# A change to a kernel

A Trainium2 kernel in Tile for eight cores. Each change is traced through the code before it is run; then its result is given, and at the end why.

## The inputs

From the reference program:

~~~python
kernel_name = 'mk_adj_resnorm_d2_adj_r2_e39ee8'
~~~

The reference program's inputs, by name, type and shape, before any split over the cores:

~~~text
x: bfloat16 [4096, 128]
adj: bfloat16 [4096, 4096]
L0_gnn_d_list: bfloat16 [3, 4096]
L0_gnn_weight: bfloat16 [128, 128]
L0_gnn_filt: bfloat16 [3, 4096]
L0_gnn_bias: bfloat16 [128]
L1_gnn_W_in: bfloat16 [128, 128]
L1_gnn_W_out: bfloat16 [128, 128]
~~~

## The kernel

This version passes the check below.

~~~python
import concourse.bass as bass
from concourse import mybir
from concourse.masks import make_identity
F32 = mybir.dt.float32
BF = mybir.dt.bfloat16
ACTF = mybir.ActivationFunctionType
ALU = mybir.AluOpType
AX = mybir.AxisListType
ET = mybir.EngineType
GROUPS = [list(range(8))]
EPS = 1e-5
def input_shard_spec():
    return {}
def kernel(tc, ins, outs):
    nc = tc.nc
    x, adj = ins["x"], ins["adj"]
    w0, wi, wo = ins["L0_gnn_weight"], ins["L1_gnn_W_in"], ins["L1_gnn_W_out"]
    dl, fl, bias = ins["L0_gnn_d_list"], ins["L0_gnn_filt"], ins["L0_gnn_bias"]
    out = outs[0]
    adj_own = adj.rearrange("(q c b a e) j -> c q b a e j", q=4, c=8, b=2, a=32, e=2)
    x_own = x.rearrange("(q c b a e) f -> c q a b (e f)", q=4, c=8, b=2, a=32, e=2)
    x_all = x.rearrange("(q w a e) f -> q a w (e f)", q=4, w=16, a=32, e=2)
    dl_own = dl.rearrange("r (q c s) -> c (r q) s", q=4, c=8)
    fl_own = fl.rearrange("r (q c s) -> c (r q) s", q=4, c=8)
    out_v = out.rearrange("(q c b a e) f -> b e q a c f", q=4, c=8, b=2, a=32, e=2)
    with (
        tc.sbuf_pool(name="sb", bufs=1) as sb,
        tc.sbuf_pool(name="tmp", bufs=3) as tmp,
        tc.psum_pool(name="ps", bufs=1) as ps,
    ):
        def bank(n, shape=(128, 512), dt=F32):
            return ps.tile(list(shape), dt, name=f"bank{n}", tag=f"bank{n}")
        L = [sb.tile([128, 4, 1024], BF, name=f"L{k}") for k in range(4)]
        AT = sb.tile([128, 16, 16, 32], F32, name="AT")
        AN = sb.tile([128, 4, 4096], BF, name="AN")
        X = sb.tile([128, 16, 258], BF, name="X")
        XO = sb.tile([128, 4, 128], BF, name="XO")
        Tm = [sb.tile([128, 128], BF, name=f"Tm{k}") for k in range(4)]
        Tall = [sb.tile([128, 8, 128], BF, name=f"Tall{k}") for k in range(4)]
        X1b = sb.tile([128, 4, 130], BF, name="X1b")
        X1f = sb.tile([128, 4, 128], F32, name="X1f")
        X1T = sb.tile([128, 4, 128], BF, name="X1T")
        Ym = [sb.tile([128, 2, 128], BF, name=f"Ym{h}") for h in range(2)]
        Yall = [sb.tile([128, 8, 2, 128], BF, name=f"Yall{h}") for h in range(2)]
        Qp = [sb.tile([128, 8, 130], BF, name=f"Qp{q}") for q in range(4)]
        Qall = [sb.tile([128, 8, 130], BF, name=f"Qall{q}") for q in range(4)]
        QT = sb.tile([128, 4, 4, 32], BF, name="QT")
        Y1 = sb.tile([128, 4, 128], F32, name="Y1")
        W0 = sb.tile([128, 128], BF, name="W0")
        WI = sb.tile([128, 128], BF, name="WI")
        WO = sb.tile([128, 128], BF, name="WO")
        BI = sb.tile([1, 128], BF, name="BI")
        ones1 = sb.tile([1, 128], BF, name="ones1")
        ones12 = sb.tile([12, 1], F32, name="ones12")
        ident = sb.tile([128, 128], BF, name="ident")
        D = sb.tile([12, 128], BF, name="D")
        FL = sb.tile([12, 128], BF, name="FL")
        V = sb.tile([12, 128], F32, name="V")
        V2 = sb.tile([12, 2, 2, 4, 32], F32, name="V2")
        M4 = sb.tile([12, 4], F32, name="M4")
        S = sb.tile([128, 4], F32, name="S")
        G = [sb.tile([128, 256], BF, name=f"G{h}") for h in range(2)]
        rdeg = sb.tile([128, 4], F32, name="rdeg")
        Fm = [sb.tile([128, 128], BF, name=f"Fm{k}") for k in range(4)]
        Fall = [sb.tile([128, 8, 128], BF, name=f"Fall{k}") for k in range(4)]
        eps = sb.tile([128, 1], F32, name="eps")
        dmy = sb.tile([128, 1], F32, name="dmy")
        ATb = AT[:].rearrange("p w k c -> p w (k c)").bitcast(BF).rearrange("p w (i e) -> p w e i", e=2)
        def recip_deg(dst, deg, n):
            z = tmp.tile([128, n], F32, name="z")
            g = tmp.tile([128, n], F32, name="g")
            nc.vector.tensor_scalar(out=z[:], in0=deg, scalar1=0.0, scalar2=None, op0=ALU.is_le)
            nc.vector.scalar_tensor_tensor(out=g[:], in0=deg, scalar=0.0, in1=z[:], op0=ALU.max, op1=ALU.add)
            nc.vector.reciprocal(out=dst, in_=g[:])
        def normalize_stats(srcs):
            n = len(srcs)
            st = tmp.tile([128, n, 6], F32, name="st")
            mv = tmp.tile([128, n, 2], F32, name="mv")
            sd = tmp.tile([128, n], F32, name="sd")
            rs = tmp.tile([128, n], F32, name="rs")
            for m, src in enumerate(srcs):
                nc.vector.bn_stats(out=st[:, m, :], in_=src)
            for m in range(n):
                nc.vector.bn_aggr(out=mv[:, m, :], in_=st[:, m, :])
            nc.scalar.activation(out=sd[:], in_=mv[:, :, 1], func=ACTF.Sqrt, bias=eps[:])
            nc.vector.reciprocal(out=rs[:], in_=sd[:])
            return mv, rs
        with (
            tc.manual_schedule(engines={ET.PE, ET.DVE, ET.Activation, ET.SP, ET.Pool}),
            tc.collective(
                replica_groups=GROUPS,
                shared_outs=[t[:] for t in (*Tall, *Yall, *Qall, *Fall)],
                sems=14,
            ) as cc,
        ):
            sems = cc.sems
            n_sent = [0]
            def send(dst, src, **pattern):
                sem = sems[n_sent[0]]
                n_sent[0] += 1
                inc = cc.remote_dma_broadcast_einops(dst[:], src, remote_sem=sem, **pattern)
                cc.wait_inc(sem, inc, acquire=[dst[:]])
            for q in range(4):
                nc.scalar.dma_start(out=X[32 * q : 32 * q + 32, :, 1:257], in_=x_all[q])
            pid_s = nc.sync.partition_id()
            for k in range(4):
                parts = 2 if k == 3 else 1
                n = 1024 // parts
                for j0 in range(0, 1024, n):
                    for q in range(4):
                        nc.sync.dma_start(
                            out=L[k][32 * q : 32 * q + 32, :, j0 : j0 + n],
                            in_=adj_own[
                                bass.ds(pid_s, 1), :, k // 2, :, k % 2, 1024 * q + j0 : 1024 * q + j0 + n
                            ].rearrange("o q a j -> a (o q) j"),
                        )
            pid_g = nc.gpsimd.partition_id()
            nc.gpsimd.dma_start(out=D[:], in_=dl_own[bass.ds(pid_g, 1)].rearrange("o r s -> (o r) s"))
            nc.gpsimd.dma_start(out=FL[:], in_=fl_own[bass.ds(pid_g, 1)].rearrange("o r s -> (o r) s"))
            make_identity(nc, ident[:])
            for q in range(4):
                nc.gpsimd.dma_start(
                    out=XO[32 * q : 32 * q + 32, :, :].rearrange("p (b e) f -> p b (e f)", b=2),
                    in_=x_own[bass.ds(pid_g, 1), q].rearrange("o a b f -> (o a) b f"),
                )
            nc.gpsimd.dma_start(out=W0[:], in_=w0[:, :])
            nc.gpsimd.dma_start(out=BI[:], in_=bias[:].unsqueeze(0))
            nc.gpsimd.dma_start(out=WI[:], in_=wi[:, :])
            nc.gpsimd.dma_start(out=WO[:], in_=wo[:, :])
            for h in range(2):
                for b in range(2):
                    for q in range(4):
                        nc.sync.dma_start(
                            out=AN[32 * q : 32 * q + 32, 2 * b : 2 * b + 2, 2048 * h : 2048 * h + 2048],
                            in_=adj_own[bass.ds(pid_s, 1), q, b, :, :, 2048 * h : 2048 * h + 2048].rearrange(
                                "o a e j -> (o a) e j"
                            ),
                        )
            nc.vector.memset(X[:, :, 0:1], 1.0)
            nc.vector.memset(X[:, :, 257:258], 1.0)
            nc.vector.memset(eps[:], EPS)
            nc.vector.memset(ones1[:], 1.0)
            nc.vector.memset(ones12[:], 1.0)
            nc.vector.memset(X1b[:, :, 128:130], 1.0)
            for q in range(4):
                nc.vector.memset(Qp[q][:, :, 129:130], 0.0)
            nc.scalar.activation(out=dmy[:], in_=eps[:], func=ACTF.Sqrt, bias=eps[:])
            nc.vector.tensor_tensor(out=V[:], in0=D[:], in1=D[:], op=ALU.mult)
            nc.vector.tensor_tensor(out=V[:], in0=V[:], in1=FL[:], op=ALU.mult)
            nc.vector.tensor_reduce(
                out=M4[:], in_=ident[0:12, 0:12].rearrange("p (r q) -> p q r", r=3), axis=AX.X, op=ALU.add
            )
            for q in range(4):
                nc.vector.tensor_scalar(
                    out=V2[:, :, :, q, :],
                    in0=V[:].rearrange("p (b a e) -> p b e a", b=2, e=2),
                    scalar1=M4[:, q : q + 1],
                    scalar2=None,
                    op0=ALU.mult,
                )
            sps = bank(3, (128, 4))
            for k in range(4):
                nc.tensor.matmul(
                    sps[:, k : k + 1],
                    lhsT=V2[:, k // 2, k % 2].rearrange("p q a -> p (q a)"),
                    rhs=ones12[:],
                    start=True,
                    stop=True,
                )
            nc.vector.tensor_copy(out=S[:], in_=sps[:])
            ups = [bank(2, (128, 256)), bank(4, (128, 256))]
            n_mm = [0, 0]
            def pass2(k, lo, hi):
                h = lo // 256
                for c in range(8):
                    nc.tensor.matmul(
                        ups[h][:, lo - 256 * h : hi - 256 * h],
                        lhsT=Tall[k][:, c, :],
                        rhs=ATb[:, 2 * c + k // 2, k % 2, lo:hi],
                        start=(n_mm[h] == 0),
                        stop=(k == 3 and c == 7),
                        skip_group_check=True,
                    )
                    n_mm[h] += 1
            for k in range(4):
                for wq in range(4):
                    nc.vector.transpose(
                        out=AT[:, 4 * wq : 4 * wq + 4, 4 * k : 4 * k + 4, :].rearrange("p w k c -> p k w c"),
                        in_=L[k][:, :, 256 * wq : 256 * wq + 256]
                        .bitcast(F32)
                        .rearrange("p q (w a) -> p q w a", a=32),
                    )
                acc = bank(k % 2)
                for w in range(16):
                    for e in range(2):
                        nc.tensor.matmul(
                            acc[:, e : e + 129],
                            lhsT=ATb[:, w, e, 128 * k : 128 * k + 128],
                            rhs=X[:, w, 129 * e : 129 * e + 129],
                            skip_group_check=True,
                            start=(w == 0 and e == 0),
                            stop=(w == 15 and e == 1),
                        )
                nc.scalar.activation(out=Tm[k][:], in_=acc[:, 1:129], func=ACTF.Copy, scale=S[:, k : k + 1])
                send(Tall[k], Tm[k][:], repeat="R p f -> S p R f")
                dg = tmp.tile([128, 1], F32, name="dg")
                nc.vector.tensor_reduce(
                    out=dg[:],
                    in_=acc[:, 0:258].rearrange("p (t s) -> p s t", s=129)[:, 0, :],
                    axis=AX.X,
                    op=ALU.add,
                )
                recip_deg(rdeg[:, k : k + 1], dg[:], 1)
                if k == 1:
                    pass2(0, 0, 256)
                elif k == 2:
                    pass2(1, 0, 256)
                    pass2(0, 256, 384)
                    pass2(1, 256, 384)
                elif k == 3:
                    pass2(0, 384, 512)
                    pass2(1, 384, 512)
                    pass2(2, 0, 256)
                    pass2(2, 256, 512)
            zps = [bank(3, (128, 2, 128)), bank(5, (128, 2, 128))]
            for h in range(2):
                nc.tensor.matmul(
                    zps[h][:].rearrange("p k f -> p (k f)"),
                    lhsT=ident[:],
                    rhs=XO[:, 2 * h : 2 * h + 2, :].rearrange("p k f -> p (k f)"),
                    start=True,
                    stop=False,
                    skip_group_check=True,
                )
                for m in range(2):
                    nc.tensor.matmul(
                        zps[h][:, m, :], lhsT=ones1[:], rhs=BI[:], start=False, stop=False, skip_group_check=True
                    )
            for h in range(2):
                pass2(3, 256 * h, 256 * h + 256)
            for h in range(2):
                nc.scalar.copy(out=G[h][:], in_=ups[h][:])
                for m in range(2):
                    nc.tensor.matmul(
                        zps[h][:, m, :],
                        lhsT=G[h][:, 128 * m : 128 * m + 128],
                        rhs=W0[:],
                        start=False,
                        stop=True,
                        skip_group_check=True,
                    )
            def p3out_bank(n):
                return bank(n, (128, 3, 129))
            def p3out(tile, q, c0, k, start):
                for c in range(c0, min(c0 + 3, 8)):
                    nc.tensor.matmul(
                        tile[:, c - c0, :],
                        lhsT=AN[:, k, 1024 * q + 128 * c : 1024 * q + 128 * c + 128],
                        rhs=X1b[:, k, 0:129],
                        start=start and c == c0,
                        stop=(k == 3),
                        skip_group_check=True,
                    )
            def p3out_evac(tile, q, c0, eng):
                n = min(3, 8 - c0)
                if eng is nc.scalar:
                    nc.scalar.copy(out=Qp[q][:, c0 : c0 + n, 0:129], in_=tile[:, 0:n, :])
                else:
                    nc.vector.tensor_copy(out=Qp[q][:, c0 : c0 + n, 0:129], in_=tile[:, 0:n, :])
            h0 = {}
            tps = {}
            for h in range(2):
                mv, rs = normalize_stats([zps[h][:, m, :] for m in range(2)])
                nmr = tmp.tile([128, 2], F32, name="nmr")
                for m in range(2):
                    nc.vector.tensor_scalar(
                        out=X1b[:, 2 * h + m, 0:128],
                        in0=zps[h][:, m, :],
                        scalar1=mv[:, m, 0:1],
                        scalar2=rs[:, m : m + 1],
                        op0=ALU.subtract,
                        op1=ALU.mult,
                    )
                nc.vector.scalar_tensor_tensor(
                    out=nmr[:], in0=mv[:, :, 0], scalar=-1.0, in1=rs[:], op0=ALU.mult, op1=ALU.mult
                )
                for m in range(2):
                    nc.scalar.activation(
                        out=X1f[:, 2 * h + m, :],
                        in_=zps[h][:, m, :],
                        func=ACTF.Identity,
                        scale=rs[:, m : m + 1],
                        bias=nmr[:, m : m + 1],
                    )
                if h == 0:
                    for i, (q, c0) in enumerate((q, c0) for q in range(2) for c0 in (0, 3, 6)):
                        h0[q, c0] = p3out_bank((6, 7, 0, 1, 2, 4)[i])
                for k in (2 * h, 2 * h + 1):
                    for (q, c0), t in h0.items():
                        p3out(t, q, c0, k, start=(k == 0))
                tp = bank(3 + 2 * h, (128, 2, 128), BF)
                for m in range(2):
                    nc.tensor.transpose(tp[:, m, :], X1b[:, 2 * h + m, 0:128], ident[:])
                nc.scalar.copy(out=X1T[:, 2 * h : 2 * h + 2, :], in_=tp[:])
                yp = bank(3 + 2 * h, (128, 2, 128))
                for m in range(2):
                    nc.tensor.matmul(yp[:, m, :], lhsT=X1T[:, 2 * h + m, :], rhs=WI[:], start=True, stop=True)
                nc.scalar.copy(out=Ym[h][:], in_=yp[:])
                send(Yall[h], Ym[h][:], repeat="R p k f -> S p R k f")
            for q in range(2):
                for c0 in (0, 3, 6):
                    p3out_evac(h0[q, c0], q, c0, nc.vector if c0 == 3 else nc.scalar)
                send(Qall[q], Qp[q][:], rearrange="R p S f -> S p R f")
            for q in range(2, 4):
                for i, c0 in enumerate((0, 3, 6)):
                    t = p3out_bank((6, 7, 0, 1, 2, 4)[3 * (q - 2) + i])
                    for k in range(4):
                        p3out(t, q, c0, k, start=(k == 0))
                    p3out_evac(t, q, c0, nc.vector if c0 == 3 else nc.scalar)
                send(Qall[q], Qp[q][:], rearrange="R p S f -> S p R f")
            accs = {}
            def p3in(k):
                accs[k] = bank((3, 5, 6, 7)[k], (128, 128))
                n = 0
                for k2 in range(4):
                    for c in range(8):
                        nc.tensor.matmul(
                            accs[k][:],
                            lhsT=ATb[:, 2 * c + k2 // 2, k2 % 2, 128 * k : 128 * k + 128],
                            rhs=Yall[k2 // 2][:, c, k2 % 2, :],
                            start=(n == 0),
                            stop=(n == 31),
                        )
                        n += 1
            def qsum(q):
                qs = tmp.tile([128, 129], F32, name="qs")
                qn = tmp.tile([128, 128], BF, name="qn")
                rc = tmp.tile([128, 1], F32, name="rc")
                nc.vector.tensor_reduce(
                    out=qs[:], in_=Qall[q][:, :, 0:129].rearrange("p r f -> p f r"), axis=AX.X, op=ALU.add
                )
                recip_deg(rc[:], qs[:, 128:129], 1)
                nc.vector.tensor_scalar(out=qn[:], in0=qs[:, 0:128], scalar1=rc[:], scalar2=None, op0=ALU.mult)
                return qn
            def qtrans(q, qn):
                tq = bank((0, 1, 2, 4)[q], (128, 128), BF)
                nc.tensor.transpose(tq[:], qn[:], ident[:])
                nc.scalar.copy(
                    out=QT[:, :, q, :].rearrange("f (b e) a -> f b e a", b=2),
                    in_=tq[:].rearrange("f (b a e) -> f b e a", b=2, e=2),
                )
            p3in(0)
            p3in(1)
            qn = [qsum(q) for q in range(2)]
            for q in range(2):
                qtrans(q, qn[q])
            p3in(2)
            qn += [qsum(q) for q in range(2, 4)]
            for q in range(2, 4):
                qtrans(q, qn[q])
            for h in range(2):
                op = bank(0 + h, (128, 2, 128))
                for m in range(2):
                    k = 2 * h + m
                    nc.tensor.matmul(
                        op[:, m, :], lhsT=QT[:, k].rearrange("f q a -> f (q a)"), rhs=WO[:], start=True, stop=True
                    )
                nc.vector.tensor_tensor(
                    out=Y1[:, 2 * h : 2 * h + 2, :], in0=op[:], in1=X1f[:, 2 * h : 2 * h + 2, :], op=ALU.add
                )
            p3in(3)
            for k in range(4):
                y = tmp.tile([128, 128], F32, name="y")
                nc.vector.scalar_tensor_tensor(
                    out=y[:], in0=accs[k][:], scalar=rdeg[:, k : k + 1], in1=Y1[:, k, :], op0=ALU.mult, op1=ALU.add
                )
                mv, rs = normalize_stats([y[:]])
                nc.vector.tensor_scalar(
                    out=Fm[k][:],
                    in0=y[:],
                    scalar1=mv[:, 0, 0:1],
                    scalar2=rs[:],
                    op0=ALU.subtract,
                    op1=ALU.mult,
                )
                send(Fall[k], Fm[k][:], repeat="R p f -> S p R f")
            for k in range(4):
                for q in range(4):
                    (nc.sync if q % 2 else nc.scalar).dma_start(
                        out=out_v[k // 2, k % 2, q], in_=Fall[k][32 * q : 32 * q + 32, :, :]
                    )
~~~

## The check

Each version is built for the chip and then run in the instruction-level simulator with its race detector on. The run must end, and the outputs must be finite and agree with the reference within bounds. A version can fail by a data race, a semaphore race, a deadlock, NaN or inf, wrong values, a read of memory that it has not written, or a refusal by the build. The simulator fills memory that was never written with NaN and refuses most reads of bytes that still belong to an earlier tile. Tile gives a tile its slot at its first write; tiles of one tag take their slots in the order in which the code first writes them, while other ready work may be reordered; a deadlock over slots is found when the kernel is built.

## Change 1, to the kernel above

~~~diff
--- before.py
+++ after.py
@@ -22,7 +22,7 @@
     x_all = x.rearrange("(q w a e) f -> q a w (e f)", q=4, w=16, a=32, e=2)
     dl_own = dl.rearrange("r (q c s) -> c (r q) s", q=4, c=8)
     fl_own = fl.rearrange("r (q c s) -> c (r q) s", q=4, c=8)
-    out_v = out.rearrange("(q c b a e) f -> b e q a c f", q=4, c=8, b=2, a=32, e=2)
+    out_v = out.rearrange("(q c b a e) f -> b q a c (e f)", q=4, c=8, b=2, a=32, e=2)
     with (
         tc.sbuf_pool(name="sb", bufs=1) as sb,
         tc.sbuf_pool(name="tmp", bufs=3) as tmp,
@@ -38,14 +38,12 @@
         Tm = [sb.tile([128, 128], BF, name=f"Tm{k}") for k in range(4)]
         Tall = [sb.tile([128, 8, 128], BF, name=f"Tall{k}") for k in range(4)]
         X1b = sb.tile([128, 4, 130], BF, name="X1b")
-        X1f = sb.tile([128, 4, 128], F32, name="X1f")
         X1T = sb.tile([128, 4, 128], BF, name="X1T")
         Ym = [sb.tile([128, 2, 128], BF, name=f"Ym{h}") for h in range(2)]
         Yall = [sb.tile([128, 8, 2, 128], BF, name=f"Yall{h}") for h in range(2)]
         Qp = [sb.tile([128, 8, 130], BF, name=f"Qp{q}") for q in range(4)]
         Qall = [sb.tile([128, 8, 130], BF, name=f"Qall{q}") for q in range(4)]
         QT = sb.tile([128, 4, 4, 32], BF, name="QT")
-        Y1 = sb.tile([128, 4, 128], F32, name="Y1")
         W0 = sb.tile([128, 128], BF, name="W0")
         WI = sb.tile([128, 128], BF, name="WI")
         WO = sb.tile([128, 128], BF, name="WO")
@@ -60,11 +58,11 @@
         M4 = sb.tile([12, 4], F32, name="M4")
         S = sb.tile([128, 4], F32, name="S")
         G = [sb.tile([128, 256], BF, name=f"G{h}") for h in range(2)]
+        Z = sb.tile([128, 4, 128], F32, name="Z")
         rdeg = sb.tile([128, 4], F32, name="rdeg")
-        Fm = [sb.tile([128, 128], BF, name=f"Fm{k}") for k in range(4)]
-        Fall = [sb.tile([128, 8, 128], BF, name=f"Fall{k}") for k in range(4)]
-        eps = sb.tile([128, 1], F32, name="eps")
-        dmy = sb.tile([128, 1], F32, name="dmy")
+        Fm = [sb.tile([128, 2, 128], BF, name=f"Fm{b}") for b in range(2)]
+        Fall = [sb.tile([128, 8, 2, 128], BF, name=f"Fall{b}") for b in range(2)]
+        Y = [sb.tile([128, 2, 128], F32, name=f"Y{b}") for b in range(2)]
         ATb = AT[:].rearrange("p w k c -> p w (k c)").bitcast(BF).rearrange("p w (i e) -> p w e i", e=2)
         def recip_deg(dst, deg, n):
             z = tmp.tile([128, n], F32, name="z")
@@ -72,19 +70,25 @@
             nc.vector.tensor_scalar(out=z[:], in0=deg, scalar1=0.0, scalar2=None, op0=ALU.is_le)
             nc.vector.scalar_tensor_tensor(out=g[:], in0=deg, scalar=0.0, in1=z[:], op0=ALU.max, op1=ALU.add)
             nc.vector.reciprocal(out=dst, in_=g[:])
-        def normalize_stats(srcs):
-            n = len(srcs)
-            st = tmp.tile([128, n, 6], F32, name="st")
-            mv = tmp.tile([128, n, 2], F32, name="mv")
-            sd = tmp.tile([128, n], F32, name="sd")
-            rs = tmp.tile([128, n], F32, name="rs")
-            for m, src in enumerate(srcs):
-                nc.vector.bn_stats(out=st[:, m, :], in_=src)
-            for m in range(n):
+        def normalize(srcs, dsts):
+            st = tmp.tile([128, 2, 6], F32, name="st")
+            mv = tmp.tile([128, 2, 2], F32, name="mv")
+            rs = tmp.tile([128, 2], F32, name="rs")
+            nm = tmp.tile([128, 1], F32, name="nm")
+            for m in range(2):
+                nc.vector.bn_stats(out=st[:, m, :], in_=srcs[m])
+            for m in range(2):
                 nc.vector.bn_aggr(out=mv[:, m, :], in_=st[:, m, :])
-            nc.scalar.activation(out=sd[:], in_=mv[:, :, 1], func=ACTF.Sqrt, bias=eps[:])
-            nc.vector.reciprocal(out=rs[:], in_=sd[:])
-            return mv, rs
+            nc.gpsimd.tensor_scalar(
+                out=rs[:], in0=mv[:, :, 1], scalar1=EPS, scalar2=-0.5, op0=ALU.add, op1=ALU.pow
+            )
+            nc.vector.scalar_tensor_tensor(
+                out=nm[:], in0=mv[:, 1, 0:1], scalar=-1.0, in1=rs[:, 1:2], op0=ALU.mult, op1=ALU.mult
+            )
+            nc.scalar.activation(out=dsts[1], in_=srcs[1], func=ACTF.Identity, scale=rs[:, 1:2], bias=nm[:])
+            nc.vector.tensor_scalar(
+                out=dsts[0], in0=srcs[0], scalar1=mv[:, 0, 0:1], scalar2=rs[:, 0:1], op0=ALU.subtract, op1=ALU.mult
+            )
         with (
             tc.manual_schedule(engines={ET.PE, ET.DVE, ET.Activation, ET.SP, ET.Pool}),
             tc.collective(
@@ -100,6 +104,8 @@
                 n_sent[0] += 1
                 inc = cc.remote_dma_broadcast_einops(dst[:], src, remote_sem=sem, **pattern)
                 cc.wait_inc(sem, inc, acquire=[dst[:]])
+            nc.vector.memset(X[:, :, 0:1], 1.0)
+            nc.vector.memset(X[:, :, 257:258], 1.0)
             for q in range(4):
                 nc.scalar.dma_start(out=X[32 * q : 32 * q + 32, :, 1:257], in_=x_all[q])
             pid_s = nc.sync.partition_id()
@@ -127,47 +133,44 @@
             nc.gpsimd.dma_start(out=BI[:], in_=bias[:].unsqueeze(0))
             nc.gpsimd.dma_start(out=WI[:], in_=wi[:, :])
             nc.gpsimd.dma_start(out=WO[:], in_=wo[:, :])
-            for h in range(2):
-                for b in range(2):
-                    for q in range(4):
-                        nc.sync.dma_start(
-                            out=AN[32 * q : 32 * q + 32, 2 * b : 2 * b + 2, 2048 * h : 2048 * h + 2048],
-                            in_=adj_own[bass.ds(pid_s, 1), q, b, :, :, 2048 * h : 2048 * h + 2048].rearrange(
-                                "o a e j -> (o a) e j"
-                            ),
-                        )
-            nc.vector.memset(X[:, :, 0:1], 1.0)
-            nc.vector.memset(X[:, :, 257:258], 1.0)
-            nc.vector.memset(eps[:], EPS)
             nc.vector.memset(ones1[:], 1.0)
             nc.vector.memset(ones12[:], 1.0)
             nc.vector.memset(X1b[:, :, 128:130], 1.0)
             for q in range(4):
                 nc.vector.memset(Qp[q][:, :, 129:130], 0.0)
-            nc.scalar.activation(out=dmy[:], in_=eps[:], func=ACTF.Sqrt, bias=eps[:])
-            nc.vector.tensor_tensor(out=V[:], in0=D[:], in1=D[:], op=ALU.mult)
-            nc.vector.tensor_tensor(out=V[:], in0=V[:], in1=FL[:], op=ALU.mult)
             nc.vector.tensor_reduce(
                 out=M4[:], in_=ident[0:12, 0:12].rearrange("p (r q) -> p q r", r=3), axis=AX.X, op=ALU.add
             )
-            for q in range(4):
-                nc.vector.tensor_scalar(
-                    out=V2[:, :, :, q, :],
-                    in0=V[:].rearrange("p (b a e) -> p b e a", b=2, e=2),
-                    scalar1=M4[:, q : q + 1],
-                    scalar2=None,
-                    op0=ALU.mult,
-                )
-            sps = bank(3, (128, 4))
-            for k in range(4):
-                nc.tensor.matmul(
-                    sps[:, k : k + 1],
-                    lhsT=V2[:, k // 2, k % 2].rearrange("p q a -> p (q a)"),
-                    rhs=ones12[:],
-                    start=True,
-                    stop=True,
-                )
-            nc.vector.tensor_copy(out=S[:], in_=sps[:])
+            def row_scale():
+                nc.gpsimd.tensor_tensor(out=V[:], in0=D[:], in1=D[:], op=ALU.mult)
+                nc.gpsimd.tensor_tensor(out=V[:], in0=V[:], in1=FL[:], op=ALU.mult)
+                for q in range(4):
+                    nc.gpsimd.tensor_scalar(
+                        out=V2[:, :, :, q, :],
+                        in0=V[:].rearrange("p (b a e) -> p b e a", b=2, e=2),
+                        scalar1=M4[:, q : q + 1],
+                        scalar2=None,
+                        op0=ALU.mult,
+                    )
+                sps = bank(6, (128, 4))
+                for k in range(4):
+                    nc.tensor.matmul(
+                        sps[:, k : k + 1],
+                        lhsT=V2[:, k // 2, k % 2].rearrange("p q a -> p (q a)"),
+                        rhs=ones12[:],
+                        start=True,
+                        stop=True,
+                    )
+                nc.scalar.copy(out=S[:], in_=sps[:])
+            def row_degree(k, acc):
+                dg = tmp.tile([128, 1], F32, name="dg")
+                nc.vector.tensor_reduce(
+                    out=dg[:],
+                    in_=acc[:, 0:258].rearrange("p (t s) -> p s t", s=129)[:, 0, :],
+                    axis=AX.X,
+                    op=ALU.add,
+                )
+                recip_deg(rdeg[:, k : k + 1], dg[:], 1)
             ups = [bank(2, (128, 256)), bank(4, (128, 256))]
             n_mm = [0, 0]
             def pass2(k, lo, hi):
@@ -182,6 +185,13 @@
                         skip_group_check=True,
                     )
                     n_mm[h] += 1
+            def load_rows(j0, n, b, q):
+                nc.sync.dma_start(
+                    out=AN[32 * q : 32 * q + 32, 2 * b : 2 * b + 2, j0 : j0 + n],
+                    in_=adj_own[bass.ds(pid_s, 1), q, b, :, :, j0 : j0 + n].rearrange("o a e j -> (o a) e j"),
+                )
+            for q in range(3):
+                load_rows(0, 2048, 0, q)
             for k in range(4):
                 for wq in range(4):
                     nc.vector.transpose(
@@ -190,6 +200,8 @@
                         .bitcast(F32)
                         .rearrange("p q (w a) -> p q w a", a=32),
                     )
+                if k:
+                    row_degree(k - 1, acc)
                 acc = bank(k % 2)
                 for w in range(16):
                     for e in range(2):
@@ -201,16 +213,19 @@
                             start=(w == 0 and e == 0),
                             stop=(w == 15 and e == 1),
                         )
+                if k == 0:
+                    row_scale()
                 nc.scalar.activation(out=Tm[k][:], in_=acc[:, 1:129], func=ACTF.Copy, scale=S[:, k : k + 1])
                 send(Tall[k], Tm[k][:], repeat="R p f -> S p R f")
-                dg = tmp.tile([128, 1], F32, name="dg")
-                nc.vector.tensor_reduce(
-                    out=dg[:],
-                    in_=acc[:, 0:258].rearrange("p (t s) -> p s t", s=129)[:, 0, :],
-                    axis=AX.X,
-                    op=ALU.add,
-                )
-                recip_deg(rdeg[:, k : k + 1], dg[:], 1)
+                if k == 3:
+                    nc.scalar.copy(out=AN[96:128, 0, 0:1], in_=Tm[3][96:128, 0:1])
+                    load_rows(0, 2048, 0, 3)
+                    for q in range(4):
+                        load_rows(0, 2048, 1, q)
+                    for j0 in (2048, 3072):
+                        for b in range(2):
+                            for q in range(4):
+                                load_rows(j0, 1024, b, q)
                 if k == 1:
                     pass2(0, 0, 256)
                 elif k == 2:
@@ -222,6 +237,7 @@
                     pass2(1, 384, 512)
                     pass2(2, 0, 256)
                     pass2(2, 256, 512)
+            row_degree(3, acc)
             zps = [bank(3, (128, 2, 128)), bank(5, (128, 2, 128))]
             for h in range(2):
                 nc.tensor.matmul(
@@ -239,7 +255,10 @@
             for h in range(2):
                 pass2(3, 256 * h, 256 * h + 256)
             for h in range(2):
-                nc.scalar.copy(out=G[h][:], in_=ups[h][:])
+                if h == 0:
+                    nc.scalar.copy(out=G[h][:], in_=ups[h][:])
+                else:
+                    nc.vector.tensor_copy(out=G[h][:], in_=ups[h][:])
                 for m in range(2):
                     nc.tensor.matmul(
                         zps[h][:, m, :],
@@ -249,6 +268,7 @@
                         stop=True,
                         skip_group_check=True,
                     )
+                normalize([zps[h][:, m, :] for m in range(2)], [X1b[:, 2 * h + m, 0:128] for m in range(2)])
             def p3out_bank(n):
                 return bank(n, (128, 3, 129))
             def p3out(tile, q, c0, k, start):
@@ -268,50 +288,31 @@
                 else:
                     nc.vector.tensor_copy(out=Qp[q][:, c0 : c0 + n, 0:129], in_=tile[:, 0:n, :])
             h0 = {}
-            tps = {}
-            for h in range(2):
-                mv, rs = normalize_stats([zps[h][:, m, :] for m in range(2)])
-                nmr = tmp.tile([128, 2], F32, name="nmr")
-                for m in range(2):
-                    nc.vector.tensor_scalar(
-                        out=X1b[:, 2 * h + m, 0:128],
-                        in0=zps[h][:, m, :],
-                        scalar1=mv[:, m, 0:1],
-                        scalar2=rs[:, m : m + 1],
-                        op0=ALU.subtract,
-                        op1=ALU.mult,
-                    )
-                nc.vector.scalar_tensor_tensor(
-                    out=nmr[:], in0=mv[:, :, 0], scalar=-1.0, in1=rs[:], op0=ALU.mult, op1=ALU.mult
-                )
-                for m in range(2):
-                    nc.scalar.activation(
-                        out=X1f[:, 2 * h + m, :],
-                        in_=zps[h][:, m, :],
-                        func=ACTF.Identity,
-                        scale=rs[:, m : m + 1],
-                        bias=nmr[:, m : m + 1],
-                    )
-                if h == 0:
-                    for i, (q, c0) in enumerate((q, c0) for q in range(2) for c0 in (0, 3, 6)):
-                        h0[q, c0] = p3out_bank((6, 7, 0, 1, 2, 4)[i])
-                for k in (2 * h, 2 * h + 1):
-                    for (q, c0), t in h0.items():
-                        p3out(t, q, c0, k, start=(k == 0))
+            for i, (q, c0) in enumerate((q, c0) for q in range(2) for c0 in (0, 3, 6)):
+                h0[q, c0] = p3out_bank((6, 7, 0, 1, 2, 4)[i])
+            for h in range(2):
                 tp = bank(3 + 2 * h, (128, 2, 128), BF)
                 for m in range(2):
                     nc.tensor.transpose(tp[:, m, :], X1b[:, 2 * h + m, 0:128], ident[:])
                 nc.scalar.copy(out=X1T[:, 2 * h : 2 * h + 2, :], in_=tp[:])
+                for (q, c0), t in h0.items():
+                    if q == 0:
+                        p3out(t, q, c0, 2 * h, start=(h == 0))
                 yp = bank(3 + 2 * h, (128, 2, 128))
                 for m in range(2):
                     nc.tensor.matmul(yp[:, m, :], lhsT=X1T[:, 2 * h + m, :], rhs=WI[:], start=True, stop=True)
                 nc.scalar.copy(out=Ym[h][:], in_=yp[:])
                 send(Yall[h], Ym[h][:], repeat="R p k f -> S p R k f")
+                for (q, c0), t in h0.items():
+                    if q == 1:
+                        p3out(t, q, c0, 2 * h, start=(h == 0))
+                for (q, c0), t in h0.items():
+                    p3out(t, q, c0, 2 * h + 1, start=False)
             for q in range(2):
                 for c0 in (0, 3, 6):
                     p3out_evac(h0[q, c0], q, c0, nc.vector if c0 == 3 else nc.scalar)
                 send(Qall[q], Qp[q][:], rearrange="R p S f -> S p R f")
-            for q in range(2, 4):
+            def p3out_late(q):
                 for i, c0 in enumerate((0, 3, 6)):
                     t = p3out_bank((6, 7, 0, 1, 2, 4)[3 * (q - 2) + i])
                     for k in range(4):
@@ -332,60 +333,63 @@
                             stop=(n == 31),
                         )
                         n += 1
+                nc.scalar.activation(out=Z[:, k, :], in_=accs[k][:], func=ACTF.Copy, scale=rdeg[:, k : k + 1])
             def qsum(q):
-                qs = tmp.tile([128, 129], F32, name="qs")
-                qn = tmp.tile([128, 128], BF, name="qn")
+                dq = tmp.tile([128, 1], F32, name="dq")
                 rc = tmp.tile([128, 1], F32, name="rc")
+                dr = tmp.tile([128, 128], BF, name="dr")
                 nc.vector.tensor_reduce(
-                    out=qs[:], in_=Qall[q][:, :, 0:129].rearrange("p r f -> p f r"), axis=AX.X, op=ALU.add
-                )
-                recip_deg(rc[:], qs[:, 128:129], 1)
-                nc.vector.tensor_scalar(out=qn[:], in0=qs[:, 0:128], scalar1=rc[:], scalar2=None, op0=ALU.mult)
-                return qn
-            def qtrans(q, qn):
-                tq = bank((0, 1, 2, 4)[q], (128, 128), BF)
-                nc.tensor.transpose(tq[:], qn[:], ident[:])
+                    out=dq[:], in_=Qall[q][:, :, 128:129].rearrange("p r o -> p o r"), axis=AX.X, op=ALU.add
+                )
+                recip_deg(rc[:], dq[:], 1)
+                nc.vector.tensor_scalar(out=dr[:], in0=ident[:], scalar1=rc[:], scalar2=None, op0=ALU.mult)
+                tq = bank(0 if q < 3 else 1, (128, 128))
+                for r in range(8):
+                    nc.tensor.matmul(tq[:], lhsT=Qall[q][:, r, 0:128], rhs=dr[:], start=(r == 0), stop=(r == 7))
                 nc.scalar.copy(
                     out=QT[:, :, q, :].rearrange("f (b e) a -> f b e a", b=2),
                     in_=tq[:].rearrange("f (b a e) -> f b e a", b=2, e=2),
                 )
+            p3out_late(2)
             p3in(0)
+            p3out_late(3)
             p3in(1)
-            qn = [qsum(q) for q in range(2)]
             for q in range(2):
-                qtrans(q, qn[q])
+                qsum(q)
             p3in(2)
-            qn += [qsum(q) for q in range(2, 4)]
-            for q in range(2, 4):
-                qtrans(q, qn[q])
-            for h in range(2):
-                op = bank(0 + h, (128, 2, 128))
+            ops = [bank(2 + 2 * h, (128, 2, 128)) for h in range(2)]
+            for h in range(2):
+                for m in range(2):
+                    nc.tensor.matmul(
+                        ops[h][:, m, :],
+                        lhsT=ident[:],
+                        rhs=X1b[:, 2 * h + m, 0:128],
+                        start=(m == 0),
+                        stop=False,
+                        skip_group_check=True,
+                    )
+            qsum(2)
+            p3in(3)
+            qsum(3)
+            for h in range(2):
                 for m in range(2):
                     k = 2 * h + m
                     nc.tensor.matmul(
-                        op[:, m, :], lhsT=QT[:, k].rearrange("f q a -> f (q a)"), rhs=WO[:], start=True, stop=True
-                    )
-                nc.vector.tensor_tensor(
-                    out=Y1[:, 2 * h : 2 * h + 2, :], in0=op[:], in1=X1f[:, 2 * h : 2 * h + 2, :], op=ALU.add
-                )
-            p3in(3)
-            for k in range(4):
-                y = tmp.tile([128, 128], F32, name="y")
-                nc.vector.scalar_tensor_tensor(
-                    out=y[:], in0=accs[k][:], scalar=rdeg[:, k : k + 1], in1=Y1[:, k, :], op0=ALU.mult, op1=ALU.add
-                )
-                mv, rs = normalize_stats([y[:]])
-                nc.vector.tensor_scalar(
-                    out=Fm[k][:],
-                    in0=y[:],
-                    scalar1=mv[:, 0, 0:1],
-                    scalar2=rs[:],
-                    op0=ALU.subtract,
-                    op1=ALU.mult,
-                )
-                send(Fall[k], Fm[k][:], repeat="R p f -> S p R f")
-            for k in range(4):
+                        ops[h][:, m, :],
+                        lhsT=QT[:, k].rearrange("f q a -> f (q a)"),
+                        rhs=WO[:],
+                        start=False,
+                        stop=True,
+                        skip_group_check=True,
+                    )
+            for h in range(2):
+                for m in range(2):
+                    k = 2 * h + m
+                    nc.vector.tensor_tensor(out=Y[h][:, m, :], in0=Z[:, k, :], in1=ops[h][:, m, :], op=ALU.add)
+                normalize([Y[h][:, m, :] for m in range(2)], [Fm[h][:, m, :] for m in range(2)])
+                send(Fall[h], Fm[h][:], repeat="R p k f -> S p R k f")
+            for h in range(2):
                 for q in range(4):
                     (nc.sync if q % 2 else nc.scalar).dma_start(
-                        out=out_v[k // 2, k % 2, q], in_=Fall[k][32 * q : 32 * q + 32, :, :]
-                    )
+                        out=out_v[h, q], in_=Fall[h][32 * q : 32 * q + 32, :, :, :].rearrange("p c e f -> p c (e f)")
+                    )
~~~

### Trace

1. The diff, in order.
 - `out_v` becomes `b q a c (e f)`.
 - `X1f`, `Y1`, `eps`, `dmy` go. `Z` and two `Y` tiles come. `Fm` and `Fall` become two tiles each, with an extra axis of 2.
 - `normalize_stats` becomes `normalize`: Pool `add`/`pow`, one row block on ACT, one on DVE; tags `st`, `mv`, `rs`, `nm`.
 - The `X` border memsets move ahead of the X loads.
 - The `AN` loads become `load_rows`: three early, the rest after `k == 3`, behind a one-column ACT copy into `AN`.
 - The row scale moves to Pool and PSUM bank 6; `row_degree` is delayed by one trip.
 - `G[1]` is evacuated on DVE; `normalize` runs inside the G loop.
 - `p3out` is reordered; the q=2,3 part becomes `p3out_late`.
 - `p3in` gains an evacuation to `Z`; `qsum` takes over the transposition; `ops` uses banks 2 and 4, seeded with `X1b`.
 - Final sum, two Fall sends, eight output DMAs.

2. Output indices. Row block k has b = k//2, e = k%2. `Fm[h][:, m, :]` holds k = 2h+m, so h is b and m is e. The send pattern is the one used for Yall, with shape [128, 8, 2, 128]. `out_v[h, q]` is [32, 8, 256] with e and f adjacent in DRAM; `Fall[h][32q:32q+32]` folds to [32, 8, 256] in the order c, e, f. At h=1, q=3 the partitions are 96..127. The shapes and the order agree.

3. Semaphores. Sends are now 4 Tall, 2 Yall, 4 Qall, 2 Fall: 12, indices 0..11 of `sems=14`. Could two sends share one? `n_sent[0] += 1` gives each its own; two stay unused and nobody waits on them.

4. AN coverage. Early: j 0..2047, b=0, q=0..2. Late: `load_rows(0, 2048, 0, 3)`, then b=1 for q=0..3, then j0 = 2048 and 3072 of width 1024 for all b, q. Together these are 4096 columns, k = 0..3, 128 partitions, once each. Does the copy into `AN[96:128, 0, 0:1]` corrupt data? The load of b=0, q=3 covers those bytes and comes later in program order, a write after write on one tile that Tile tracks. The copy's source `Tm[3]` was just written by ACT. SP waits there on ACT; `Tm[3]` needs L[3], whose loads stand earlier on SP. No cycle.

5. Early loop. At k=1, DVE runs four transposes, then `row_degree(0, acc)` with the old `acc`, since rebinding comes after. Trip k=2 takes bank 0 again; the readers of acc0 are Tm[0]'s activation and row_degree(0), both earlier in program order. After the loop `row_degree(3, acc)` reads bank 1. `rdeg` is complete before `p3in` reads it.

6. Row scale. Pool computes V from D and FL, which are written by DMAs earlier on Pool; M4 comes from DVE before the loop, from `ident` alone. V2 gets q=0..3 all written. All operands are SBUF, so the Trainium skill's ban on PSUM for GpSimd is respected. `sps` goes to bank 6, four columns each with start=True, none accumulating later; ACT copies S before the Tm[0] activation. PE has acc0's matmuls ahead of it, not anything waiting on S. Nothing circular.

7. `normalize`. Is any operand unwritten or illegal? `st` gets m=0,1; `mv` both; Pool reads `mv[:, :, 1]` in SBUF and writes both columns of `rs`. Variance plus 1e-5 is positive, so power -0.5 is finite. `nm` = -mean·rs for m=1, and Identity gives rs·x+nm; the m=0 path gives (x-mean)·rs. ACT and DVE both read bank zps[h]: the skill calls two engines on one bank × quadrant a collision, reads included. Is that open? Tile serializes same-bank accesses of two engines within a tensor, so they are ordered. The second use reads SBUF `Y`.

8. G loop order. DVE: statistics h0, wait on Pool, write X1b block 0, then copy G[1]. PE: G[0] products, then wait on G[1]. ACT: G[0], then Identity h0. G[1] needs only ups[1] (bank 4), complete after `pass2(3, 256, 512)`. Every wait points backwards.

9. Bank slots by first write. bank0: acc0, acc2, h0(0,6), late(2,6), tq0, tq1, tq2. bank1: acc1, acc3, h0(1,0), late(3,0), tq3. bank2: ups0, h0(1,3), late(3,3), ops0. bank3: zps0, tp, yp, accs0. bank4: ups1, h0(1,6), late(3,6), ops1. bank5: zps1, tp, yp, accs1. bank6: sps, h0(0,0), late(2,0), accs2. bank7: h0(0,3), late(2,3), accs3. Does any successor start before its predecessor's last reader in program order? p3in(2) on bank 6 follows the evacuation in `p3out_late(2)`; ops on 2 and 4 follow `p3out_late(3)`; accs0 follows Ym[0]'s copy. None does.

10. Accumulation in `p3out`. At h=0, k=0 starts with start=True only at c == c0; the other columns find cleared bits and overwrite. k=1 adds, then at h=1 k=2 and k=3 add with start False. A tile is 3·129·4 = 1548 bytes, within 2048.

11. `qsum`. dq sums the eight degree columns; dr is diag(rc) in bf16; the eight matmuls give Σr Qall[p, r, f]·rc[p] at [f, p], the transposed normalized sum. Group flags are r=0 and r=7. This rounds rc to bf16 where qn was rounded before: comparable size. QT's rearrangement is unchanged. PE meets Qall[0] only after this core's Qall[3] send has been set up, so no core withholds what another needs.

12. `ops`. Seed m=0 with start=True clears the whole bank; seed m=1 overwrites cleared columns, and does not touch m=0. The WO products then add to both. Seeding passes through PE, the safe way by the skill's PSUM page. Residual x1 is now bf16 rather than fp32, about 2^-9 relative, beside other bf16 operands; the final sum reads `Z` from SBUF and one PSUM input, legal on DVE.

13. Removed tiles: `eps` and `dmy` have no remaining reader; `X1f`, `Y1`, `y` likewise. `Z[:, k, :]` is written in each p3in(k) before the final sum. Space: Z and Y replace X1f and Y1 at equal size, Fm/Fall totals are unchanged, and the tmp tags shrink. tmp tags with three buffers turn over four times at most in `normalize` and `dr`, each after its older readers in program order.

14. No fault was met. The riskiest new access is the late `AN` load behind the dummy copy, ordered by the overlap on `AN[96:128, 0, 0:1]`; the two-engine read of zps is ordered by same-bank tracking. Residual doubts are the Pool `pow` operand rules and the bf16 residual against unprinted bounds. The forecast is a pass.

Verdict before the run: it passes the check (chance of passing: 83 in 100).

### Result

The version was refused by the build.

~~~text
AssertionError: tensor_scalar on nc.gpsimd: op0=add and op1=pow must each be one of bypass, add, subtract, mult, max, min, is_equal, is_gt, is_ge, is_le, is_lt, the Pool engine's TENSOR_SCALAR op set (neuron-cc: NCC_IXCG966 "Instruction engine check failed (Pool)"; a bit-vector op pair is a Vector-engine-only form there, NCC_IBIR766). not_equal and the bit-vector ops run on nc.vector.tensor_scalar; divide, pow, mod and abs_max on neither engine's tensor_scalar
~~~

## Trying a fix

The message refuses a `tensor_scalar` on `nc.gpsimd` whose pair is op0=add, op1=pow. The only such pair is in `normalize`, where the change wrote `scalar1=EPS, scalar2=-0.5, op0=ALU.add, op1=ALU.pow` for `rs`. `add` is in the printed Pool set and `pow` is not, so `pow` alone sets off the refusal. The message also excludes `pow` from the Vector form, so moving the line to `nc.vector` would not help. A repair has to supply 1/sqrt(variance + EPS) for both columns by supported operations. The ScalarE Sqrt with an `eps` bias, followed by the VectorE reciprocal, did this in the passing kernel. It needs `eps` again, which the change removed. Mending `normalize` serves both call sites. The other Pool `tensor_scalar`, in `row_scale`, uses only `mult` and stands.

~~~diff
--- before.py
+++ after.py
@@ -61,4 +61,5 @@
         Z = sb.tile([128, 4, 128], F32, name="Z")
         rdeg = sb.tile([128, 4], F32, name="rdeg")
+        eps = sb.tile([128, 1], F32, name="eps")
         Fm = [sb.tile([128, 2, 128], BF, name=f"Fm{b}") for b in range(2)]
         Fall = [sb.tile([128, 8, 2, 128], BF, name=f"Fall{b}") for b in range(2)]
@@ -74,4 +75,5 @@
             st = tmp.tile([128, 2, 6], F32, name="st")
             mv = tmp.tile([128, 2, 2], F32, name="mv")
+            sd = tmp.tile([128, 2], F32, name="sd")
             rs = tmp.tile([128, 2], F32, name="rs")
             nm = tmp.tile([128, 1], F32, name="nm")
@@ -80,7 +82,6 @@
             for m in range(2):
                 nc.vector.bn_aggr(out=mv[:, m, :], in_=st[:, m, :])
-            nc.gpsimd.tensor_scalar(
-                out=rs[:], in0=mv[:, :, 1], scalar1=EPS, scalar2=-0.5, op0=ALU.add, op1=ALU.pow
-            )
+            nc.scalar.activation(out=sd[:], in_=mv[:, :, 1], func=ACTF.Sqrt, bias=eps[:])
+            nc.vector.reciprocal(out=rs[:], in_=sd[:])
             nc.vector.scalar_tensor_tensor(
                 out=nm[:], in0=mv[:, 1, 0:1], scalar=-1.0, in1=rs[:, 1:2], op0=ALU.mult, op1=ALU.mult
@@ -134,4 +135,5 @@
             nc.gpsimd.dma_start(out=WI[:], in_=wi[:, :])
             nc.gpsimd.dma_start(out=WO[:], in_=wo[:, :])
+            nc.vector.memset(eps[:], EPS)
             nc.vector.memset(ones1[:], 1.0)
             nc.vector.memset(ones12[:], 1.0)
~~~

No `pow` remains, and both replacement calls have the forms that built in the passing kernel. `eps` is written on DVE well before its first use. ScalarE waits for `mv`, DVE then waits for `sd`, and the Identity comes after both in program order, so no circle arises. The added space is one fp32 column and three buffers of two. The main risk is a fault that the early refusal hid, such as the reordered PSUM use, the late `AN` loads or the bf16 residual against the bounds. Chance of passing: 84 in 100.

The patched version passed the check.

The passing run confirms that the build accepts the patched `normalize` and that the rest of the change meets the check, including the reordered PSUM use, the late `AN` loads and the bf16 residual; nothing was run on a chip. The patch cures the fault for the check. It gives up computing `rs` on Pool, so ScalarE and DVE take that work back; the other parts of the change stay.

## Why change 1 failed

The rule that decides the case comes from the message: an op outside the engine's `tensor_scalar` set is refused when the kernel is built, whatever its operands and values. Before the change, `normalize_stats` took the root with `ACTF.Sqrt` on ScalarE and inverted it with `nc.vector.reciprocal`, so the kernel's code wrote no `ALU.pow` and no `tensor_scalar` on `nc.gpsimd`.

On a chip. The build refuses this version, so no program exists and nothing reaches a chip.

The trace in hindsight. Step 7 went wrong. It asked whether any operand was "unwritten or illegal", then checked only memory and value: "Pool reads `mv[:, :, 1]` in SBUF" and "power -0.5 is finite". Whether Pool's `tensor_scalar` has a `pow` op was assumed. Step 14 then named "the Pool `pow` operand rules" as a residual doubt and still forecast a pass. The printed diff showed the warning: a Sqrt and reciprocal that had passed were replaced by the only `ALU.pow` in the kernel, on an engine for which the first kernel's printed code writes no `tensor_scalar`. Nothing shown before the run lists Pool's op set for `tensor_scalar`, which was ground for doubt; the exact list came from the message.

Step 14's "No fault was met" is false, and it put the late `AN` load first among the risks, leaving the line that the build refused among the residual doubts. The patched version passed with that load unchanged.

To carry over. When a change moves arithmetic to GpSimd or introduces an ALU op not used before in the kernel, check `op0` and `op1` of each `tensor_scalar` against that engine's op set, apart from memory and numerical range; `pow` is accepted on neither engine's `tensor_scalar`.
